# A change to a kernel

A Trainium2 kernel in raw Bass. Each change is traced through the code before it is run; then its result is given, and at the end why.

## The inputs

From the reference program:

~~~python
kernel_name = 'mk_prb_d1_jaxref_r8_275fd1'
~~~

The reference program's inputs, by name, type and shape:

~~~text
L0_attn_x: float32 [2, 1024, 128]
L0_attn_Wq: float32 [128, 1024]
L0_attn_Wk: float32 [128, 1024]
L0_attn_Wv: float32 [128, 1024]
L0_attn_Wproj: float32 [1024, 128]
L0_attn_q_rms_w: float32 [64]
L0_attn_k_rms_w: float32 [64]
L0_attn_omega: float32 [16]
L0_attn_u: float32 [16, 64]
L0_ffn_gate_weight: float32 [32, 128]
L0_ffn_gate_up_proj: float32 [32, 192, 128]
L0_ffn_down_proj: float32 [32, 128, 96]
~~~

## The kernel

This version passes the check below. Parts that the changes do not touch are left out, as marked.

~~~python
import concourse.bass as bass
from concourse import mybir
from contextlib import ExitStack
B, T, C = 2, 1024, 128
H, D = 16, 64
E, TOPK, CAP, F = 32, 8, 128, 96
P = 128
N = B * T
NT = N // P
TB = T // P
NPAIR = B * H // 2
ROW = C + E
NROWS = N + CAP
CH = 512
AUG = 64
MROW = 96
NEG = -1.0e30
K_ID, K_NP, K_SLOT, K_ONES, K_UM, K_SL, K_OWN = 0, 128, 129, 257, 385, 387, 419
K_END = K_OWN + CAP // 4
K_MR, K_MT, K_ALL = K_END, K_END + P, K_END + 2 * P
MAXC = []
for _ib in range(TB):
    _w = P * (_ib + 1)
    if _w > CH:
        MAXC += [(_ib, 0, CH, False), (_ib, CH, _w - CH, True)]
    else:
        MAXC += [(_ib, 0, _w, True)]
STC = []
for _c in range(2):
    for _jb in range(TB):
        _q0 = max(P * _jb, CH * _c)
        if _q0 < CH * (_c + 1):
            STC += [(_jb, _c, _q0, CH * (_c + 1) - _q0, _q0 == P * _jb)]
NC = len(STC)
HALF_DONE = max(i for i, _s in enumerate(STC) if _s[1] == 0)
LAG = 3
FIRST_MAX = (1, 3)
MAX_ROW = (9, 9)
SUMS = (10, 3)
VALUES = (9, 10)
PROJECT = (9, 10)
assert NC == len(MAXC) == 12
PREP = ["q0", "q1", "k0", "k1", "nq0", "nq1", "nk0", "nk1"]
USES = {
# ... lines 45 to 50 left out
N_PRO, N_FIRST, N_MID, N_LAST = (len(USES[k]) for k in ("PRO", "FIRST", "MID", "LAST"))
assert N_PRO % 2 == 0 and N_FIRST % 2 == 0 and N_MID % 2 == 0 and N_LAST % 2 == 0
def use(kind, s, name):
# ... lines 54 to 58 left out
    elif kind == "MID":
        base = (s - 1) * N_MID + (N_PRO + N_FIRST)
        half = (s - 1) * (N_MID // 2) + (N_PRO + N_FIRST) // 2
    else:
        base = N_PRO + N_FIRST + (NPAIR - 2) * N_MID
        if kind == "FIN":
            base += N_LAST
        half = base // 2
    return k % 2, base + k + 1, half + k // 2
def wait(eng, sem, value):
    if isinstance(value, int) and value <= 0:
        return
    eng.wait_ge(sem, value)
def layer(nc, x, w3, wproj, qw, kw, om, u, gwt, gup, dwn, cst, augq, out):
    f32, r32, bf16, u32 = mybir.dt.float32, mybir.dt.float32r, mybir.dt.bfloat16, mybir.dt.uint32
    ALU, ACT, AX = mybir.AluOpType, mybir.ActivationFunctionType, mybir.AxisListType
    ctx = ExitStack()
    with ctx:
        def sb(name, shape, dt=f32):
            return ctx.enter_context(nc.sbuf_tensor(name, shape, dt))
        def sem(name):
            return ctx.enter_context(nc.semaphore(name))
        table = nc.dram_tensor("token_table", [NROWS, ROW], f32).ap()
        total = nc.dram_tensor("residual_and_experts", [NROWS, C], f32).ap()
        K = sb("consts", [P, K_END])
# ... lines 84 to 86 left out
        blk_ones = K[:, K_ONES:K_ONES + P]
        head_of = K[:, K_UM:K_UM + 2]
        slopes = K[:, K_SL:K_SL + 2 * NPAIR]
        own_slot_no = K[:, K_OWN:K_OWN + CAP // 4]
        maskb = sb("mask_bf16", [P, 3 * P], bf16)
        ident_b, mask_qk, mask_kq = maskb[:, 0:P], maskb[:, P:2 * P], maskb[:, 2 * P:3 * P]
        qwk = sb("qk_norm_weights", [P, 3])
        omE = sb("minus_omega", [P, 3, 2 * NPAIR])
        uc = sb("u_columns", [P, 3, NPAIR])
        U2 = sb("u_pair", [P, 2])
        eps = sb("eps", [P, 2])
        gw = sb("router_weight", [P, E])
        PRT = sb("probs", [P, 4 * CH + CAP])
        PR = PRT[:, 0:4 * CH].rearrange("p (i w) -> p i w", w=CH)
        X = PRT[:, 0:N].rearrange("p (t c) -> p t c", c=C)
        ACC = sb("attn_out_T", [P, 4 * T])
        acc = ACC[:, 0:N]
        R = ACC[:, 3 * T:4 * T].rearrange("p (j r) -> p j r", r=P)
        xh, xl = sb("xn_hi", [P, N], r32), sb("xn_lo", [P, N], r32)
        wraw = sb("w_raw", [P, 3 * P])
        wh, wl = sb("w_hi", [P, 3 * P], r32), sb("w_lo", [P, 3 * P], r32)
        RAW = sb("qk", [P, 2, T])
        SQ = sb("qk_sq", [P, 2, T])
        LO = SQ
        HIT = sb("qk_hi", [P, N], r32)
        HI = HIT[:, :].rearrange("p (a t) -> p a t", a=2)
        GT = sb("gate_work", [P, 6, 2 * TB])
        QM, KM = ([sb(f"{n}{i}", [P, 2, T], r32) for i in range(2)] for n in ("QM", "KM"))
        XX = [sb(f"cross{i}", [P, 2, 2, T], r32) for i in range(2)]
        QX, KX = ([XX[i][:, k, :, :] for i in range(2)] for k in range(2))
        V = [sb(f"v{i}", [P, TB, 2, P]) for i in range(2)]
        mx = sb("row_max_halves", [P, 4, 2])
        mcol = sb("row_max", [P, TB])
        mrow = sb("minus_max_row", [TB, 2, P], r32)
        RLT = sb("inverse_sums", [P, T], r32)
        RL = RLT[0:D, :].bitcast(f32)
        Y = sb("y", [P, T])
        wp = sb("w_proj", [P, C])
        idxT = sb("slot_token", [P, E], u32)
        idxc = [sb(f"slot_token_pair{i}", [P, 2], u32) for i in range(2)]
        G = [sb(f"gathered{i}", [P, 2, ROW]) for i in range(2)]
        wgu = [sb(f"w_gate_up{i}", [P, 2, 2 * F]) for i in range(2)]
        wdn = [sb(f"w_down{i}", [F, 2, C]) for i in range(2)]
        XG = sb("gathered_T", [P, 2 * CAP])
        SGP = sb("silu_work", [P, 3, 2 * CAP])
        SG = SGP[0:F, :, :]
        YW = sb("expert_rows", [P, 2, C])
        xf = HIT[:, :].bitcast(f32)
        def inside(host, *sizes):
            at = [sum(sizes[:i]) for i in range(len(sizes) + 1)]
            return [host[:, at[i]:at[i + 1]] for i in range(len(sizes))]
        XW, ONES = inside(ACC, NT * ROW, CH)
        XW = XW.rearrange("p (t r) -> p t r", r=ROW)
        prob, repl, chosen = (m.rearrange("p (t e) -> p t e", e=E)
                              for m in inside(HIT[:, :].bitcast(f32), NT * E, NT * E, NT * E))
        CUM = PRT[:, :]
        masks, ZR = inside(Y, 2 * P, ROW)
        selr = Y[:, :].bitcast(bf16).rearrange("p (t g e) -> p t g e", g=4, e=E)
        rows, rows_f = RLT[0:MROW - AUG + 1, :], RLT[D:D + MROW - AUG + 1, :].bitcast(f32)
        stats = SGP[:, 0, 0:6 * NT].rearrange("p (t k) -> p t k", k=6)
        mv = SGP[:, 0, 6 * NT:8 * NT].rearrange("p (t k) -> p t k", k=2)
        rs = SGP[:, 0, 8 * NT:10 * NT].rearrange("p (k t) -> p k t", k=2)
        tops = SGP[:, 1, 0:NT * TOPK].rearrange("p (t k) -> p t k", k=TOPK)
        rsum = SGP[:, 2, 0:3 * NT].rearrange("p (k t) -> p k t", k=3)
        idx = SGP[:, 2, 3 * NT:3 * NT + E].bitcast(u32)
        res = RAW[:, :, :].rearrange("p a (t c) -> p (a t) c", c=C)
        fin = SQ[:, :, :].rearrange("p a (t c) -> p (a t) c", c=C)
        SM = ctx.enter_context(nc.psum_tensor("SM", [P, 2, CH], f32))
        ST = ctx.enter_context(nc.psum_tensor("ST", [P, 2, CH], f32))
        AV = ctx.enter_context(nc.psum_tensor("AV", [P, T], f32))
        XB = ctx.enter_context(nc.psum_tensor("XB", [P, 2, CH], f32))
        S = {n: sem(n) for n in (
            "const_in", "x_in", "w_in", "wp_in", "we_in", "gather_in", "table_out", "total_out", "out_out",
            "consts_ready", "mask_ready", "stats_ready", "ln_var", "ln_rstd", "xn_ready", "zero_ready",
            "xt_psum", "xt_copied", "xh_ready", "xl_ready", "logit_psum", "logit_done", "selr_ready",
            "selT_psum", "selT_done", "idx_ready", "rt", "rt_exp", "omega_exp", "u_sq",
            "u_psum", "u_ln", "u_ready", "rows_ready", "rows_in", "v_ones", "bias_zero", "acc_zero", "wts_ready",
            "eps_ready", "pool_steps", "sp_steps",
            "spare_ready", "spare_free0", "spare_free1",
            "w_hi_ready", "w_lo_ready", "raw_ready", "sq_ready", "rs_ready", "qk_ready", "hi_ready",
            "lo_q_ready", "lo_k_ready", "main_in", "cross_in", "v_ready", "u2_ready", "gl_ready",
            "gate_abs", "gate_exp", "gate_ln", "gs", "bias_ready", "bias_rows_0", "bias_rows_1",
            "max_scores", "max_taken", "max_ready", "mrow_ready", "mrow_in", "scores", "probs_ready",
            "pv_done", "sum_ln", "sum_inv", "y_ready", "proj_added",
            "idxc_ready", "xg_ready", "sg_exp", "sg", "h_ready", "yw_ready", "scatter_done", "final_ready", "res_in")}
        spare_free = [S["spare_free0"], S["spare_free1"]]
        block = ctx.enter_context(nc.Block())
        MAIN, CROSS = 4, 8
        def batch(s):
            return s // (H // 2)
        def pair(s):
            return s % (H // 2)
        @block.sync
        def _(sp):
            sp.dma_start(X[:, :, :], x.rearrange("(t p) c -> p t c", p=P)).then_inc(S["x_in"], 16)
            for dst, src in ((K[:, :], cst[:, 0:K_END]), (masks, cst[:, K_END:K_ALL]), (rows_f, augq),
                             (qwk[:, 0:1], qw), (qwk[:, 1:2], kw),
                             (omE[:, 0, :], om), (uc[:, 0, :], u), (gw[:, :], gwt)):
                sp.dma_start(dst, src).then_inc(S["const_in"], 16)
            def stand(value):
                if not isinstance(value, int):
                    sp.sem_inc(S["sp_steps"], 1)
            def load_w(s, wait_for):
                if wait_for is not None:
                    wait(sp, S["w_hi_ready"], wait_for)
                    wait(sp, S["w_lo_ready"], wait_for)
                sp.dma_start(wraw[:, :], w3[bass.ds(pair(s), 1), :, :].rearrange("a p n -> (a p) n")
                             ).then_inc(S["w_in"], 16)
            def spread(s, b):
                wait(sp, S["pv_done"], NC * (2 * s - 2))
                stand(s)
                for t in (0, 1):
                    sp.wait_ge(S["hi_ready"], 2 * s + t + 1)
                    main, cross = ((QM, QX), (KM, KX))[t]
                    for a in range(2):
# ... lines 202 to 211 left out
            def load_experts(s, b):
                if not isinstance(s, int) or s >= 2:
                    sp.wait_ge(S["yw_ready"], s - 1)
                sp.dma_start(wgu[b][:, :, :], gup[bass.ds(s, 1), :, :].rearrange("a p (e n) -> (a p) e n", e=2)
                             ).then_inc(S["we_in"], 16)
                sp.dma_start(wdn[b][:, :, :], dwn[bass.ds(s, 1), :, :].rearrange("a p (e n) -> (a p) e n", e=2)
                             ).then_inc(S["we_in"], 16)
# ... lines 219 to 235 left out
            def period(s, b, kind):
                if kind != "LAST":
                    load_w(s + 2, s + 2)
                load_experts(s, b)
                if kind != "LAST":
                    spread(s + 1, 1 - b)
                if kind != "FIRST":
                    _, ready, _ = use(kind, s, "pr1")
                    sp.wait_ge(S["spare_ready"], ready)
                sp.dma_start(wp[:, :], wproj[bass.ds(pair(s), 1), :, :].rearrange("a p n -> (a p) n")
                             ).then_inc(S["wp_in"], 16)
# ... lines 247 to 261 left out
        def _(pe):
            mm = nc.tensor.matmul
            def mm3(o, whi, wlo, xhi, xlo):
                mm(o, wlo, xhi, start=True, stop=False)
                mm(o, whi, xlo, start=False, stop=False)
                return mm(o, whi, xhi, start=False, stop=True)
            def spare(kind, s, name):
                bank, ready, earlier = use(kind, s, name)
                wait(pe, spare_free[bank], earlier)
                return XB[:, bank, :]
            def project(kind, s, name, bt):
                o = spare(kind, s, name)
                i, c = "qk".index(name[0]), int(name[1])
                w, tokens = slice(i * P, (i + 1) * P), slice(bt * T + c * CH, bt * T + (c + 1) * CH)
                mm3(o, wh[:, w], wl[:, w], xh[:, tokens], xl[:, tokens]).then_inc(S["spare_ready"], 1)
            def values(kind, s, name, bt):
                o = spare(kind, s, name)
                for j in range(4):
                    block = slice(bt * T + int(name[1]) * CH + j * P, bt * T + int(name[1]) * CH + (j + 1) * P)
                    last = mm3(o[:, j * P:(j + 1) * P], xh[:, block], xl[:, block], wh[:, 2 * P:], wl[:, 2 * P:])
                last.then_inc(S["spare_ready"], 1)
            def head_norm(kind, s, name):
                o = spare(kind, s, name)
                t, c = "qk".index(name[1]), int(name[2])
                mm(o, blk_ones, SQ[:, t, c * CH:(c + 1) * CH], start=True, stop=True).then_inc(S["spare_ready"], 1)
            def gate(kind, s):
                o = spare(kind, s, "gate")
                for j in range(TB):
                    last = mm(o[:, 2 * j:2 * j + 2], RAW[:, 1, j * P:(j + 1) * P], U2[:, :], start=True, stop=True)
                last.then_inc(S["spare_ready"], 1)
            def bias_rows(kind, s, name):
                o = spare(kind, s, name)
                c = int(name[3])
                for j in range(4):
                    last = nc.tensor.transpose(o[:, j * P:(j + 1) * P], R[:, 4 * c + j, :], ident)
                last.then_inc(S["spare_ready"], 1)
            def prep(kind, s, p, bt, step):
                if step == 1:
                    pe.wait_ge(S["w_hi_ready"], p + 1)
                    pe.wait_ge(S["w_lo_ready"], p + 1)
                    for n in ("q0", "q1"):
                        project(kind, s, n, bt)
                elif step == 3:
                    for n in ("k0", "k1"):
                        project(kind, s, n, bt)
                elif step == 5:
                    pe.wait_ge(S["sq_ready"], 2 * p + 1)
                    for n in ("nq0", "nq1"):
                        head_norm(kind, s, n)
                elif step == 7:
                    pe.wait_ge(S["sq_ready"], 2 * p + 2)
                    for n in ("nk0", "nk1"):
                        head_norm(kind, s, n)
                elif step == 10:
                    pe.wait_ge(S["qk_ready"], 2 * p + 2)
                    pe.wait_ge(S["u2_ready"], p + 1)
                    gate(kind, s)
            def prep_values(kind, s, p, bt, step):
                if step == 1:
                    pe.wait_ge(S["bias_ready"], p + 1)
                    for n in ("aug0", "aug1"):
                        bias_rows(kind, s, n)
                elif step in VALUES:
                    values(kind, s, f"v{VALUES.index(step)}", bt)
            def max_chunk(n, b, a, i):
                ib, j0, w, diag = MAXC[i]
                wait(pe, S["max_taken"], NC * n + i - 1)
                o = SM[:, i % 2, 0:w]
                last = mm(o, QM[b][0:MROW, a, ib * P:(ib + 1) * P], KM[b][0:MROW, a, j0:j0 + w],
                          start=True, stop=not diag)
                if diag:
                    last = mm(SM[:, i % 2, w - P:w], ident_b, mask_qk, start=False, stop=True)
                last.then_inc(S["max_scores"], 1)
            def max_row(kind, s, name, n):
                o = spare(kind, s, name)
                pe.wait_ge(S["max_ready"], n + 1)
                nc.tensor.transpose(o[0:TB, 0:P], mcol[:, :], ident).then_inc(S["spare_ready"], 1)
            def score_chunk(n, b, a, i):
                jb, c, q0, w, diag = STC[i]
                wait(pe, S["probs_ready"], NC * n + i - 1)
                o = ST[:, i % 2, 0:w]
                keys = slice(jb * P, (jb + 1) * P)
                mm(o, KX[b][:, a, keys], QX[b][:, a, q0:q0 + w], start=True, stop=False)
                last = mm(o, KM[b][0:MROW + 1, a, keys], QM[b][0:MROW + 1, a, q0:q0 + w], start=False, stop=not diag)
                if diag:
                    last = mm(ST[:, i % 2, 0:P], ident_b, mask_kq, start=False, stop=True)
                last.then_inc(S["scores"], 1)
            def moe_step(kind, s, b, step):
                if step == 2:
                    pe.wait_ge(S["gather_in"], 32 * (s + 1))
                    o = spare(kind, s, "mx")
                    for e in range(2):
                        last = nc.tensor.transpose(o[:, e * P:(e + 1) * P], G[b][:, e, 0:C], ident)
                    last.then_inc(S["spare_ready"], 1)
                elif step == 4:
                    pe.wait_ge(S["xg_ready"], s + 1)
                    pe.wait_ge(S["we_in"], 32 * (s + 1))
                    o = spare(kind, s, "mgu")
                    for gu in range(2):
                        for e in range(2):
                            at = gu * 2 * CAP + e * CAP
                            last = mm(o[0:F, at:at + CAP], wgu[b][:, e, gu * F:(gu + 1) * F],
                                      XG[:, e * CAP:(e + 1) * CAP], start=True, stop=True)
                    last.then_inc(S["spare_ready"], 1)
                elif step == 8:
                    pe.wait_ge(S["h_ready"], s + 1)
                    o = spare(kind, s, "meo")
                    for e in range(2):
                        last = mm(o[:, e * C:(e + 1) * C], SG[:, 2, e * CAP:(e + 1) * CAP], wdn[b][:, e, :],
                                  start=True, stop=True)
                    last.then_inc(S["spare_ready"], 1)
            def project_out(kind, s, p, halves):
                if 0 in halves:
                    pe.wait_ge(S["y_ready"], 4 * p + 4)
                    pe.wait_ge(S["wp_in"], 16 * (p + 1))
                for c in halves:
                    o = spare(kind, s, f"pr{c}")
                    mm(o, wp[:, :], Y[:, c * CH:(c + 1) * CH], start=True, stop=True).then_inc(S["spare_ready"], 1)
            pe.wait_ge(S["consts_ready"], 1)
            pe.wait_ge(S["u_sq"], 1)
            mm(AV[:, 0:NPAIR], blk_ones, uc[:, 1, :], start=True, stop=True).then_inc(S["u_psum"], 1)
            for g in range(4):
                pe.wait_ge(S["xn_ready"], g + 1)
# ... lines 385 to 388 left out
            for t in range(NT):
                if t % 4 == 0:
                    pe.wait_ge(S["xt_copied"], t // 4 + 1)
                last = mm(SM[:, 0, t * E:(t + 1) * E], xf[:, t * P:(t + 1) * P], gw[:, :], start=True, stop=True)
            last.then_inc(S["logit_psum"], 1)
            pe.wait_ge(S["xh_ready"], 4)
            pe.wait_ge(S["xl_ready"], 4)
            pe.wait_ge(S["u_ready"], 1)
            for step in range(NC):
                prep("PRO", 0, 0, 0, step)
                if step == 7:
                    pe.wait_ge(S["selr_ready"], 1)
                    pe.wait_ge(S["mask_ready"], 1)
                    for g in range(4):
                        o = (ST, SM)[g // 2][:, g % 2, :]
                        for j in range(4):
                            last = mm(o[:, j * P:(j + 1) * P],
                                      selr[:, 4 * g + j, :, :].rearrange("p g e -> p (g e)"), ident_b,
                                      start=True, stop=True)
                        last.then_inc(S["selT_psum"], 1)
            for step in range(VALUES[0]):
                prep_values("PRO", 0, 0, 0, step)
            pe.wait_ge(S["selT_done"], 4)
            def first_use(p, with_rows):
                pe.wait_ge(S["main_in"], 16 * MAIN * (p + 1))
                pe.wait_ge(S["bias_rows_0"], 2 * (p + 1))
                pe.wait_ge(S["bias_rows_1"], 2 * (p + 1))
                if with_rows:
                    pe.wait_ge(S["rows_in"], 16 * 8)
            first_use(0, True)
            for i in range(NC):
                max_chunk(0, 0, 0, i)
# ... lines 421 to 423 left out
            def values_product(n, b, a, k):
                jb, c, q0, w, _ = STC[k]
                if k == 0 and a == 0:
                    pe.wait_ge(S["v_ready"], n + 2)
                if jb == 0:
                    wait(pe, S["y_ready"], 2 * n - 1 + c)
                o = AV[:, q0:q0 + w]
                pe.wait_ge(S["probs_ready"], NC * n + k + 1)
                mm(o, V[b][:, jb, a, :], PR[:, k % 4, 0:w], start=(jb == 0), stop=(jb == 4 * c + 3)
                   ).then_inc(S["pv_done"], 1)
            def slot(s, b, a, kind, bt, nxt):
                n = 2 * s + a
                nb = b if a == 0 else 1 - b
                pe.wait_ge(S["mrow_in"], 16 * (n + 1))
                if a == 0:
                    pe.wait_ge(S["cross_in"], 16 * CROSS * (s + 1))
                first = FIRST_MAX[a]
                for i in range(NC):
                    score_chunk(n, b, a, i)
                    if nxt and first <= i < first + 6:
                        if i == first and a == 1:
                            first_use(s + 1, False)
                        max_chunk(n + 1, nb, 1 - a, 2 * (i - first))
                    if i >= LAG:
                        values_product(n, b, a, i - LAG)
                    elif not (kind == "FIRST" and a == 0):
                        values_product(n - 1, 1 - b if a == 0 else b, 1 - a, NC + i - LAG)
                    if nxt and first <= i < first + 6:
                        max_chunk(n + 1, nb, 1 - a, 2 * (i - first) + 1)
                    if i == MAX_ROW[a] and nxt:
                        max_row(kind, s, "ma" if a == 0 else "mb", n + 1)
                    if a == 0 and i in PROJECT and kind != "FIRST":
                        project_out(kind, s, s - 1, (PROJECT.index(i),))
# ... lines 457 to 462 left out
            def period(s, b, kind, bt):
                slot(s, b, 0, kind, bt, True)
                slot(s, b, 1, kind, bt, kind != "LAST")
            pe.wait_ge(S["v_ones"], 1)
# ... lines 467 to 485 left out
        def _(act):
            fn = nc.scalar.activation
            def taken(kind, s, name):
                bank, ready, _ = use(kind, s, name)
                act.wait_ge(S["spare_ready"], ready)
                return XB[:, bank, :], spare_free[bank]
            def split_weights(p):
                act.wait_ge(S["w_in"], 16 * (p + 1))
                fn(wh[:, :], wraw[:, :], ACT.Copy).then_inc(S["w_hi_ready"], 1)
            def prep(kind, s, p, pb, step):
                if step in (2, 4):
# ... lines 497 to 499 left out
                    for c in range(2):
# ... lines 501 to 503 left out
                        act.wait_ge(S["raw_ready"], 4 * p + 2 * t + c + 1)
                        act.sem_inc(free, 1)
                    fn(SQ[:, t, :], RAW[:, t, :], ACT.Square).then_inc(S["sq_ready"], 1)
                elif step in (6, 8):
# ... lines 508 to 519 left out
                elif step == 11:
                    act.wait_ge(S["gl_ready"], p + 1)
                    fn(GT[:, 1, :], GT[:, 0, :], ACT.Abs).then_inc(S["gate_abs"], 1)
                    act.wait_ge(S["gate_abs"], p + 1)
                    fn(GT[:, 2, :], GT[:, 1, :], ACT.Exp, scale=-1.0).then_inc(S["gate_exp"], 1)
                    act.wait_ge(S["gate_exp"], p + 1)
                    fn(GT[:, 1, :], GT[:, 2, :], ACT.Ln, bias=1.0).then_inc(S["gate_ln"], 1)
            def prep_values(kind, s, p, pb, step):
                if step == 1:
                    wait(act, S["pv_done"], NC * (2 * p - 2))
                    o, free = taken(kind, s, "aug0")
                    for a in range(2):
                        fn(KM[pb][AUG:AUG + 32, a, 0:CH], o[AUG + 32 * a:AUG + 32 * a + 32, :],
                           ACT.Copy).then_inc(S["bias_rows_0"], 1)
                    act.wait_ge(S["bias_rows_0"], 2 * p + 2)
                    act.sem_inc(free, 1)
                elif step - 1 in VALUES:
                    c = VALUES.index(step - 1)
# ... lines 538 to 540 left out
            def max_row(kind, s, name, n, b, a, par):
                o, free = taken(kind, s, name)
                wait(act, S["mrow_in"], 16 * (n - 1))
                fn(mrow[:, par, :], o[0:TB, 0:P], ACT.Copy, scale=-1.0).then_inc(S["mrow_ready"], 1)
                act.wait_ge(S["mrow_ready"], n + 1)
                act.sem_inc(free, 1)
                act.dma_start(QM[b][MROW:MROW + 1, a, :].rearrange("o (k q) -> o k q", q=P).bitcast(f32),
                              mrow[:, par, :].bitcast(f32)).then_inc(S["mrow_in"], 16)
            def inverse_sums(n, c):
                act.wait_ge(S["pv_done"], NC * n + (HALF_DONE + 1 if c == 0 else NC))
                wait(act, S["y_ready"], 2 * n - 1 + c)
                half = RL[:, c * CH:(c + 1) * CH]
                fn(half, AV[D:2 * D, c * CH:(c + 1) * CH], ACT.Ln).then_inc(S["sum_ln"], 1)
                act.wait_ge(S["sum_ln"], 2 * n + c + 1)
                fn(half, half, ACT.Exp, scale=-1.0).then_inc(S["sum_inv"], 1)
            def moe_step(kind, s, step):
                if step == 3:
                    o, free = taken(kind, s, "mx")
                    fn(XG[:, :], o[:, 0:2 * CAP], ACT.Copy).then_inc(S["xg_ready"], 1)
                    act.wait_ge(S["xg_ready"], s + 1)
                    act.sem_inc(free, 1)
                elif step == 5:
                    bank, ready, _ = use(kind, s, "mgu")
# ... lines 564 to 604 left out
            def slot(s, b, a, kind, nxt):
                n = 2 * s + a
                for i in range(NC):
# ... lines 608 to 611 left out
                    if i == MAX_ROW[a] and nxt:
                        nb = b if a == 0 else 1 - b
                        max_row(kind, s, "ma" if a == 0 else "mb", n + 1, nb, 1 - a, 1 - a)
                    if i == SUMS[1] and not (kind == "FIRST" and a == 0):
                        inverse_sums(n - 1, 1)
                    if i == SUMS[0]:
# ... lines 618 to 624 left out
            def period(s, b, kind):
                slot(s, b, 0, kind, True)
                slot(s, b, 1, kind, kind != "LAST")
            period(0, 0, "FIRST")
# ... lines 629 to 634 left out
        def _(dve):
            v = nc.vector
            def taken(kind, s, name):
                bank, ready, _ = use(kind, s, name)
                dve.wait_ge(S["spare_ready"], ready)
                return XB[:, bank, :], spare_free[bank]
            def diag(row0):
                return bass.AP(ACC[:, :].tensor, 3 * T + AUG + row0, [[4 * T, P], [P + 1, TB], [32, 2]])
            def gate_bias(p):
                def step(k):
                    return GS * p + k
                GS = 4
                dve.wait_ge(S["gate_ln"], p + 1)
                v.scalar_tensor_tensor(GT[:, 3, :], GT[:, 0, :], 0.0, GT[:, 1, :], op0=ALU.max, op1=ALU.add
                                       ).then_inc(S["gs"], 1)
                dve.wait_ge(S["gs"], step(1))
                v.tensor_tensor(GT[:, 4, :].rearrange("p (j a) -> p j a", a=2),
                                GT[:, 3, :].rearrange("p (j a) -> p j a", a=2),
                                omE[:, 0, bass.ds(2 * p, 2)].unsqueeze(1).to_broadcast([P, TB, 2]), ALU.mult
                                ).then_inc(S["gs"], 1)
                dve.wait_ge(S["gs"], step(2))
                g3 = GT[:, 4, :].rearrange("p (j a) -> p j a", a=2)
                j3 = GT[:, 5, :].rearrange("p (j a) -> p j a", a=2)
                v.tensor_scalar(GT[:, 5, :], GT[:, 4, :], neg_p, None, ALU.mult).then_inc(S["gs"], 1)
                v.tensor_copy(diag(0).bitcast(r32), g3)
                dve.wait_ge(S["gs"], step(3))
                Rv = R[:, :, AUG:AUG + 64].rearrange("p j (a r) -> p j a r", a=2)
                v.tensor_copy(Rv[:, :, :, 16].bitcast(r32), j3).then_inc(S["gs"], 1)
                dve.wait_ge(S["gs"], step(4))
                v.tensor_tensor(diag(8), g3, diag(0), ALU.subtract)
                v.tensor_tensor(Rv[:, :, :, 17], j3, Rv[:, :, :, 16], ALU.subtract).then_inc(S["bias_ready"], 1)
            def split_weights(p):
                dve.wait_ge(S["w_hi_ready"], p + 1)
                v.tensor_tensor(wl[:, :], wraw[:, :], wh[:, :].bitcast(f32), ALU.subtract
                                ).then_inc(S["w_lo_ready"], 1)
            def prep(kind, s, p, pb, step):
                if step == 0:
                    v.tensor_scalar(U2[:, :], head_of, uc[:, 0, bass.ds(p, 1)], None, ALU.mult
                                    ).then_inc(S["u2_ready"], 1)
                elif step in (7, 9):
                    t = (step - 7) // 2
                    dve.wait_ge(S["rs_ready"], 2 * p + t + 1)
                    v.scalar_tensor_tensor(RAW[:, t, :], RAW[:, t, :], qwk[:, 2 - t:3 - t], SQ[:, t, :],
                                           op0=ALU.mult, op1=ALU.mult).then_inc(S["qk_ready"], 1)
                elif step == 10:
                    o, free = taken(kind, s, "gate")
                    v.tensor_copy(GT[:, 0, :], o[:, 0:2 * TB]).then_inc(S["gl_ready"], 1)
                    dve.wait_ge(S["gl_ready"], p + 1)
                    dve.sem_inc(free, 1)
            def prep_values(kind, s, p, pb, step):
                if step == 1:
                    wait(dve, S["pv_done"], NC * (2 * p - 2))
                    o, free = taken(kind, s, "aug1")
                    for a in range(2):
                        v.tensor_copy(KM[pb][AUG:AUG + 32, a, CH:T], o[AUG + 32 * a:AUG + 32 * a + 32, :]
                                      ).then_inc(S["bias_rows_1"], 1)
                    dve.wait_ge(S["bias_rows_1"], 2 * p + 2)
                    dve.sem_inc(free, 1)
                elif step - 1 in VALUES:
                    c = VALUES.index(step - 1)
                    o, free = taken(kind, s, f"v{c}")
                    v.tensor_copy(V[pb][:, 4 * c:4 * c + 4, :, 0:D], o.rearrange("p (j a d) -> p j a d", j=4, a=2)
                                  ).then_inc(S["v_ready"], 1)
                    dve.wait_ge(S["v_ready"], 2 * p + c + 1)
                    dve.sem_inc(free, 1)
                    if c == 1:
                        split_weights(p + 1)
            def max_chunk(n, i):
                ib, j0, w, _ = MAXC[i]
                dve.wait_ge(S["max_scores"], NC * n + i + 1)
                o = mcol[:, ib:ib + 1] if ib < 4 else mx[:, ib - 4, j0 // CH:j0 // CH + 1]
                if i == 0:
                    wait(dve, S["mrow_ready"], n)
                last = v.tensor_reduce(o, SM[:, i % 2, 0:w], axis=AX.X, op=ALU.max).then_inc(S["max_taken"], 1)
                if i == NC - 1:
                    dve.wait_ge(S["max_taken"], NC * (n + 1))
                    v.tensor_tensor(mcol[:, 4:8], mx[:, :, 0], mx[:, :, 1], ALU.max).then_inc(S["max_ready"], 1)
            def normalise(n, a, p, c):
                dve.wait_ge(S["sum_inv"], 2 * n + c + 1)
                if a == 0:
                    wait(dve, S["proj_added"], 2 * p)
                half = slice(c * CH, (c + 1) * CH)
                v.tensor_tensor(Y[D * a:D * a + D, half], AV[0:D, half], RL[:, half], ALU.mult
                                ).then_inc(S["y_ready"], 1)
            def add_projection(kind, s, p, halves):
                for c in halves:
                    o, free = taken(kind, s, f"pr{c}")
                    dst = acc[:, bass.ds(batch(p) * T + c * CH, CH)]
                    v.tensor_tensor(dst, o, dst, ALU.add).then_inc(S["proj_added"], 1)
                    dve.wait_ge(S["proj_added"], 2 * p + c + 1)
                    dve.sem_inc(free, 1)
            def moe_step(kind, s, b, step):
                if step == 6:
                    bank, ready, _ = use(kind, s, "mgu")
                    up = XB[0:F, bank, 2 * CAP:4 * CAP]
                    gt = XB[0:F, bank, 0:2 * CAP]
                    dve.wait_ge(S["sg_exp"], 3 * s + 3)
                    v.tensor_tensor(SG[:, 1, :], gt, SG[:, 0, :], ALU.mult).then_inc(S["sg"], 1)
                    dve.wait_ge(S["sg"], s + 1)
                    v.tensor_tensor(SG[:, 2, :], up, SG[:, 1, :], ALU.mult).then_inc(S["h_ready"], 1)
                    dve.wait_ge(S["h_ready"], s + 1)
                    dve.sem_inc(spare_free[bank], 1)
                elif step == 8:
                    o, free = taken(kind, s, "meo")
                    wait(dve, S["scatter_done"], 32 * s)
                    for e in range(2):
                        last = v.tensor_scalar(YW[:, e, :], o[:, e * C:(e + 1) * C],
                                               G[b][:, e, bass.ds(2 * s + (C + e), 1)], None, ALU.mult)
                    last.then_inc(S["yw_ready"], 1)
                    dve.wait_ge(S["yw_ready"], s + 1)
                    dve.sem_inc(free, 1)
            count = [0]
            def rt(ins):
                count[0] += 1
                ins.then_inc(S["rt"], 1)
                dve.wait_ge(S["rt"], count[0])
            dve.wait_ge(S["x_in"], 16)
            for t in range(NT):
                v.bn_stats(stats[:, t, :], X[:, t, :]).then_inc(S["stats_ready"], 1)
            dve.wait_ge(S["stats_ready"], NT)
            for t in range(NT):
                v.bn_aggr(mv[:, t, :], stats[:, t, :]).then_inc(S["ln_var"], 1)
            dve.wait_ge(S["const_in"], 16 * 8)
            v.tensor_copy(maskb[:, 0:P], ident)
            v.tensor_copy(maskb[:, P:3 * P], masks).then_inc(S["mask_ready"], 1)
            rt(v.tensor_tensor(uc[:, 1, :], uc[:, 0, :], uc[:, 0, :], ALU.mult))
            dve.sem_inc(S["u_sq"], 1)
            dve.sem_inc(S["consts_ready"], 1)
            rt(v.tensor_scalar(qwk[:, 2:3], qwk[:, 0:1], 0.125, None, ALU.mult))
            dve.wait_ge(S["ln_rstd"], 2)
            dve.wait_ge(S["ln_var"], NT)
            for t in range(NT):
                last = v.tensor_scalar(XW[:, t, 0:C], X[:, t, :], mv[:, t, 0:1], rs[:, 1, t:t + 1],
                                       ALU.subtract, ALU.mult)
                if t % 4 == 3:
                    last.then_inc(S["xn_ready"], 1)
            dve.wait_ge(S["u_psum"], 1)
            v.tensor_scalar(uc[:, 1, :], AV[:, 0:NPAIR], float(D), 1e-12, ALU.mult, ALU.max).then_inc(S["u_ln"], 1)
            for g in range(4):
                dve.wait_ge(S["xt_psum"], g + 1)
                v.tensor_copy(xf[:, g * CH:(g + 1) * CH], ST[:, g % 2, :]).then_inc(S["xt_copied"], 1)
            dve.wait_ge(S["u_ln"], 3)
            rt(v.tensor_scalar(uc[:, 1, :], uc[:, 1, :], 0.125, None, ALU.mult))
            v.tensor_tensor(uc[:, 0, :], uc[:, 0, :], uc[:, 1, :], ALU.mult).then_inc(S["u_ready"], 1)
            dve.wait_ge(S["u_ready"], 1)
            dve.wait_ge(S["omega_exp"], 3)
            rt(v.scalar_tensor_tensor(omE[:, 2, :], omE[:, 0, :], 0.0, omE[:, 1, :], op0=ALU.max, op1=ALU.add))
            rt(v.tensor_tensor(omE[:, 0, :], omE[:, 2, :], slopes, ALU.mult))
            split_weights(0)
            for g in range(4):
                dve.wait_ge(S["xh_ready"], g + 1)
                v.tensor_tensor(xl[:, g * CH:(g + 1) * CH], xf[:, g * CH:(g + 1) * CH],
                                xh[:, g * CH:(g + 1) * CH].bitcast(f32), ALU.subtract).then_inc(S["xl_ready"], 1)
            dve.wait_ge(S["logit_psum"], 1)
            lg = SM[:, 0, :].rearrange("p (t e) -> p t e", e=E)
            rt(v.tensor_reduce(rsum[:, 0, :], lg, axis=AX.X, op=ALU.max))
            v.tensor_tensor(chosen, lg, rsum[:, 0, :].unsqueeze(2).to_broadcast([P, NT, E]), ALU.subtract
                            ).then_inc(S["rt_exp"], 1)
            def choose():
# ... lines 794 to 796 left out
                for t in range(NT):
                    v.max(tops[:, t, :], prob[:, t, :]).then_inc(S["logit_done"], 1)
                dve.wait_ge(S["logit_done"], NT)
                for t in range(NT):
# ... lines 801 to 806 left out
            def weights():
                rt(v.tensor_tensor(repl, prob, chosen, ALU.mult))
                rt(v.tensor_reduce(rsum[:, 1, :], repl, axis=AX.X, op=ALU.add))
                rt(v.reciprocal(rsum[:, 2, :], rsum[:, 1, :]))
                v.tensor_tensor(XW[:, :, C:ROW], repl, rsum[:, 2, :].unsqueeze(2).to_broadcast([P, NT, E]), ALU.mult
                                ).then_inc(S["wts_ready"], 1)
            def counts():
                v.tensor_copy(CUM[:, N:N + CAP], slot_no)
                rt(v.memset(ONES, 1.0))
                for g in range(4):
                    dve.wait_ge(S["selT_psum"], g + 1)
                    v.tensor_tensor_scan(CUM[:, g * CH:(g + 1) * CH], ONES, (ST, SM)[g // 2][:, g % 2, :],
                                         0.0 if g == 0 else CUM[:, g * CH - 1:g * CH],
                                         ALU.mult, ALU.add).then_inc(S["selT_done"], 1)
                    dve.wait_ge(S["selT_done"], g + 1)
            def find_slots(h):
                last = v.max_index(idx[:, 8 * h:8 * h + 8], own_slot_no[:, 8 * h:8 * h + 8], CUM)
                if h == 3:
                    rt(last)
                    v.transpose(idxT[:, :], idx[:, :]).then_inc(S["idx_ready"], 1)
# ... lines 827 to 847 left out
            def slot(s, b, a, kind, nxt):
                n = 2 * s + a
                first = FIRST_MAX[a]
                for i in range(NC):
                    if a == 1 and i == 0 and kind != "LAST":
                        gate_bias(s + 1)
                    if nxt and first <= i < first + 6:
                        max_chunk(n + 1, 2 * (i - first))
                        max_chunk(n + 1, 2 * (i - first) + 1)
                    if i == SUMS[1] + 1 and not (kind == "FIRST" and a == 0):
                        normalise(n - 1, 1 - a, s - 1 if a == 0 else s, 1)
                    if a == 0 and kind != "LAST":
                        prep(kind, s, s + 1, 1 - b, i)
# ... lines 861 to 868 left out
            def period(s, b, kind):
                slot(s, b, 0, kind, True)
                slot(s, b, 1, kind, kind != "LAST")
            period(0, 0, "FIRST")
# ... lines 873 to 880 left out
            for g in range(4):
                o, free = taken("FIN", 0, f"ft{g}")
                v.tensor_tensor(fin[:, 4 * g:4 * g + 4, :], o.rearrange("p (t c) -> p t c", c=C),
                                res[:, 4 * g:4 * g + 4, :], ALU.add).then_inc(S["final_ready"], 1)
                dve.wait_ge(S["final_ready"], g + 1)
                dve.sem_inc(free, 1)
        @block.gpsimd
        def _(pool):
            g_ = nc.gpsimd
            def stand(value):
                if not isinstance(value, int):
                    pool.sem_inc(S["pool_steps"], 1)
            g_.memset(ZR[:, :], 0.0).then_inc(S["zero_ready"], 1)
            g_.memset(eps[:, :], 1e-5).then_inc(S["eps_ready"], 2)
# ... lines 895 to 901 left out
            def split(p):
                for t, done in ((0, S["lo_q_ready"]), (1, S["lo_k_ready"])):
                    pool.wait_ge(S["hi_ready"], 2 * p + t + 1)
                    stand(p)
                    g_.tensor_tensor(LO[:, t, :], RAW[:, t, :], HI[:, t, :].bitcast(f32), ALU.subtract
                                     ).then_inc(done, 1)
            def gather(s, b):
                if not isinstance(s, int) or s >= 2:
                    pool.wait_ge(S["yw_ready"], s - 1)
                    stand(s)
                g_.tensor_copy(idxc[b][:, :], idxT[:, bass.ds(2 * s, 2)]).then_inc(S["idxc_ready"], 1)
                pool.wait_ge(S["idxc_ready"], s + 1)
                stand(s)
                for e in range(2):
                    g_.indirect_dma_start(out=G[b][:, e, :], out_offset=None, in_=table,
                                          in_offset=bass.IndirectOffsetOnAxis(ap=idxc[b][:, e:e + 1], axis=0)
                                          ).then_inc(S["gather_in"], 16)
                pool.wait_ge(S["gather_in"], 32 * (s + 1))
                stand(s)
            def scatter(s, b):
                pool.wait_ge(S["yw_ready"], s + 1)
                stand(s)
                for e in range(2):
                    g_.indirect_dma_start(out=total,
                                          out_offset=bass.IndirectOffsetOnAxis(ap=idxc[b][:, e:e + 1], axis=0),
                                          in_=YW[:, e, :], in_offset=None, compute_op=ALU.add
                                          ).then_inc(S["scatter_done"], 16)
                    pool.wait_ge(S["scatter_done"], 32 * s + 16 * (e + 1))
                    stand(s)
            split(0)
            pool.wait_ge(S["idx_ready"], 1)
# ... lines 933 to 936 left out
            def period(s, b, kind):
                if kind != "LAST":
                    split(s + 1)
                scatter(s, b)
                if kind != "LAST":
                    gather(s + 1, 1 - b)
# ... lines 943 to 947 left out
_INPUTS = ("x", "w3", "wproj", "qw", "kw", "om", "u", "gwt", "gup", "dwn", "cst", "augq")
def _constants(np):
# ... lines 950 to 958 left out
    k[:, K_SL:K_SL + 2 * NPAIR] = -np.tile(2.0 ** (-8.0 * (np.arange(H) + 1) / H), B)[None, :]
# ... lines 960 to 967 left out
def kernel(L0_attn_x, L0_attn_Wq, L0_attn_Wk, L0_attn_Wv, L0_attn_Wproj, L0_attn_q_rms_w, L0_attn_k_rms_w,
# ... lines 969 to 972 left out
    def pairs(w):
        return np.asarray(w).reshape(C, H // 2, 2 * D).transpose(1, 0, 2)
    cst, augq = _constants(np)
    arrays = {
# ... lines 977 to 979 left out
        "qw": np.tile(np.asarray(L0_attn_q_rms_w), 2)[:, None],
        "kw": np.tile(np.asarray(L0_attn_k_rms_w), 2)[:, None],
        "om": np.broadcast_to(np.tile(np.asarray(L0_attn_omega), B)[None, :], (P, 2 * NPAIR)),
        "u": np.tile(np.asarray(L0_attn_u).reshape(H // 2, 2 * D).T, (1, B)),
# ... lines 984 to 992 left out
    ins = [nc.dram_tensor(f"in_{k}", arrays[k].shape, mybir.dt.from_np(arrays[k].dtype), kind="ExternalInput").ap()
           for k in _INPUTS]
    out = nc.dram_tensor("out", (N, C), mybir.dt.float32, kind="ExternalOutput").ap()
# ... lines 996 to 999 left out
~~~

## The check

Each version is built for the chip and then run in the instruction-level simulator with its race detector on. The run must end, and the outputs must be finite and agree with the reference within bounds. A version can fail by a data race, a semaphore race, a deadlock, NaN or inf, wrong values, a read of memory that it has not written, or a refusal by the build. The simulator fills memory that was never written with NaN and refuses most reads of bytes that still belong to an earlier tile.

## Change 1, to the kernel above

~~~diff
--- before.py
+++ after.py
@@ -117,6 +117,8 @@
         V = [sb(f"v{i}", [P, TB, 2, P]) for i in range(2)]
         mx = sb("row_max_halves", [P, 4, 2])
         mcol = sb("row_max", [P, TB])
+        causal = sb("causal_of_max", [P, CH])
+        biased = sb("causal_scores", [P, 2, CH], bf16)
         mrow = sb("minus_max_row", [TB, 2, P], r32)
         RLT = sb("inverse_sums", [P, T], r32)
         RL = RLT[0:D, :].bitcast(f32)
@@ -165,7 +167,7 @@
             "spare_ready", "spare_free0", "spare_free1",
             "w_hi_ready", "w_lo_ready", "raw_ready", "sq_ready", "rs_ready", "qk_ready", "hi_ready",
             "lo_q_ready", "lo_k_ready", "main_in", "cross_in", "v_ready", "u2_ready", "gl_ready",
-            "gate_abs", "gate_exp", "gate_ln", "gs", "bias_ready", "bias_rows_0", "bias_rows_1",
+            "gate_abs", "gate_exp", "gate_ln", "gs", "causal_ready", "dve_steps", "bias_ready", "bias_rows_0", "bias_rows_1",
             "max_scores", "max_taken", "max_ready", "mrow_ready", "mrow_in", "scores", "probs_ready",
             "pv_done", "sum_ln", "sum_inv", "y_ready", "proj_added",
             "idxc_ready", "xg_ready", "sg_exp", "sg", "h_ready", "yw_ready", "scatter_done", "final_ready", "res_in")}
@@ -328,9 +330,7 @@
                 wait(pe, S["max_taken"], NC * n + i - 1)
                 o = SM[:, i % 2, 0:w]
                 last = mm(o, QM[b][0:MROW, a, ib * P:(ib + 1) * P], KM[b][0:MROW, a, j0:j0 + w],
-                          start=True, stop=not diag)
-                if diag:
-                    last = mm(SM[:, i % 2, w - P:w], ident_b, mask_qk, start=False, stop=True)
+                          start=True, stop=True)
                 last.then_inc(S["max_scores"], 1)
             def max_row(kind, s, name, n):
                 o = spare(kind, s, name)
@@ -699,13 +699,21 @@
                     dve.sem_inc(free, 1)
                     if c == 1:
                         split_weights(p + 1)
+            def stand(value):
+                if not isinstance(value, int):
+                    dve.sem_inc(S["dve_steps"], 1)
             def max_chunk(n, i):
-                ib, j0, w, _ = MAXC[i]
+                ib, j0, w, diag = MAXC[i]
                 dve.wait_ge(S["max_scores"], NC * n + i + 1)
                 o = mcol[:, ib:ib + 1] if ib < 4 else mx[:, ib - 4, j0 // CH:j0 // CH + 1]
                 if i == 0:
                     wait(dve, S["mrow_ready"], n)
-                last = v.tensor_reduce(o, SM[:, i % 2, 0:w], axis=AX.X, op=ALU.max).then_inc(S["max_taken"], 1)
+                if diag:
+                    stand(n)
+                    v.tensor_tensor_reduce(biased[:, i % 2, 0:w], SM[:, i % 2, 0:w], causal[:, CH - w:CH], 1.0, NEG,
+                                           ALU.add, ALU.max, o).then_inc(S["max_taken"], 1)
+                else:
+                    v.tensor_reduce(o, SM[:, i % 2, 0:w], axis=AX.X, op=ALU.max).then_inc(S["max_taken"], 1)
                 if i == NC - 1:
                     dve.wait_ge(S["max_taken"], NC * (n + 1))
                     v.tensor_tensor(mcol[:, 4:8], mx[:, :, 0], mx[:, :, 1], ALU.max).then_inc(S["max_ready"], 1)
@@ -757,6 +765,9 @@
             dve.wait_ge(S["const_in"], 16 * 8)
             v.tensor_copy(maskb[:, 0:P], ident)
             v.tensor_copy(maskb[:, P:3 * P], masks).then_inc(S["mask_ready"], 1)
+            v.memset(causal[:, 0:CH - P], 0.0)
+            v.tensor_copy(causal[:, CH - P:CH], masks[:, 0:P]).then_inc(S["causal_ready"], 1)
+            dve.wait_ge(S["causal_ready"], 1)
             rt(v.tensor_tensor(uc[:, 1, :], uc[:, 0, :], uc[:, 0, :], ALU.mult))
             dve.sem_inc(S["u_sq"], 1)
             dve.sem_inc(S["consts_ready"], 1)
~~~

### Trace

1. The hunks in order.
 - SBUF: `causal` [128, 512] f32 and `biased` [128, 2, 512] bf16 are added.
 - Semaphores: `causal_ready` and `dve_steps` are added.
 - TensorE `max_chunk`: the `ident_b, mask_qk` matmul into `SM[:, i % 2, w - P:w]` is removed, and `stop=True` is always set.
 - VectorE `max_chunk`: diagonal chunks use `tensor_tensor_reduce` from SM bank i % 2 plus `causal[:, CH - w:CH]` into `biased[:, i % 2, 0:w]`, with the max into `o`. `stand(n)` precedes it. Other chunks keep `tensor_reduce`.
 - VectorE prologue: `causal` is filled by a memset and a copy of `masks[:, 0:P]`, followed by a wait on `causal_ready`.

2. Space. Growth is 512·4 + 2·512·2 = 4096 bytes per partition. The largest printed tensors are QM and KM 32768, XX 32768, ACC 16384, xh and xl 16384, V 16384, PRT 8704, and RAW, SQ and HIT 8192 each. With the small ones the printed allocations come to 179000 bytes, so the new figure is 183096. The Trainium skill's SBUF page gives about 208 KiB usable, so roughly 29 KiB remains. The two new semaphores join a list of under a hundred, against the 256 on the core, of which some are reserved.

3. Does the mask still land on the right columns? `MAXC` is (0,0,128,T), (1,0,256,T), (2,0,384,T), (3,0,512,T), (4,0,512,F), (4,512,128,T), and so on to (7,512,512,T). In every diagonal chunk the last 128 columns are the diagonal block. `causal[:, CH-w:CH]` has w columns: w−128 zeros, then the mask. For w = 128 the slice is 384:512, mask only; for w = 512 it is 0:512. The removed product gave ident.T @ mask_qk = mask_qk, and `maskb[:, P:2P]` was copied from `masks[:, 0:P]`, the source of the new copy. Orientation and columns agree.

4. Who writes `causal` before its first read? `memset(causal[:, 0:CH - P])` covers 0:384 and the copy covers 384:512, so all 512 columns are written. Both run on VectorE, whose queue is strict FIFO, and `dve.wait_ge(S["causal_ready"], 1)` waits for the copy. The memset carries no increment of its own. Between it and the first max chunk lie many VectorE instructions that are waited on, beginning with the copy; the pipeline cannot still hold it.

5. Is `masks` intact when read? It lies in `Y[:, 0:256]`. The load is covered by `wait_ge(S["const_in"], 16 * 8)`, since eight DMAs each add 16 and only the total is awaited. `ZR` occupies Y from column 256, so the GpSimd memset does not overlap. `selr` reuses Y through `choose`, whose body is partly left out, but it is called later on VectorE than the `causal_ready` wait. No overwrite comes earlier.

6. Removing the second matmul: does the SM group still start and end correctly? The remaining matmul has `start=True, stop=True`, overwrites columns 0:w and carries the `max_scores` increment itself. VectorE reads only 0:w. The removed block contained no wait. Each chunk still gives one increment, so 12 per n remains.

7. SM bank reuse. TensorE chunk i waits `max_taken >= 12n + i - 1`. For n = 0, i = 2 that is 1, so chunk 0's read has finished. For n = 1, i = 0 it is 11, so chunks 0 to 10 of n = 0 are done; chunk 11 uses the other bank. Each VectorE branch increments `max_taken` once, on the instruction that reads the bank. No two engines meet in a bank.

8. Can two writes to one `biased` half overlap? Diagonal i values are 0, 1, 2, 3, 5, 7, 9, 11. For i = 5, `max_scores >= 12n + 6` implies TensorE passed `max_taken >= 12n + 4`, so chunk 3, the previous user of half 1, has completed. For i = 11 the same chain gives `max_taken >= 12n + 10`, so chunk 9 is complete. Across n, chunk 0 follows 12n + 11 completions, beyond chunk 2; chunk 1 follows 12(n+1), beyond chunk 11. Nothing reads `biased`. The banks' ordering carries over to the scratch halves.

9. Is the accumulator output ordered with its readers? `o` is `mcol[:, ib]` for ib < 4, else `mx[:, ib-4, 1]` on diagonal chunks. At i = 11 `dve.wait_ge(S["max_taken"], NC * (n + 1))` precedes the combining max. The next n overwrites `mcol` only after `mrow_ready >= n`, which follows the transpose of the old `mcol` and hence its `max_ready`. The skill's VectorE page says an accumulator op is two instructions, main and accumulator read. The increment belongs to the whole call here; nothing printed shows it firing before the read. A small doubt stays.

10. Operand rules. The inputs are one PSUM and one SBUF tensor, within the limit of one PSUM input per VectorE instruction. The bf16 output goes to SBUF, so PSUM's 4-byte write rule does not apply. `o` is f32, [128, 1]. All operands start at partition 0. The argument order, with 1.0 as scale and `NEG` as initial value, cannot be checked from the printed text. A max into f32 is not a low-precision sum.

11. Values. Masked entries become about −1e30, finite in f32 and bf16. `NEG` as the initial value is below any real score, and every row has its own diagonal key. If the max were taken after bf16 rounding, it would shift all of a row's exponents by one small amount, which cancels between numerator and sum; scores are scaled by 0.125 after normalisation. No output change beyond rounding follows.

12. Do `stand(n)` and the semaphores bring a race or a hang? `dve_steps` is only incremented, by VectorE, and never awaited. `causal_ready` has one increment and one wait on the same engine, the increment being earlier in the queue. For integer n `stand` does nothing; for a register n it places a `sem_inc` between the wait and the reduce, as GpSimd's `stand` does. Wait counts elsewhere are unchanged.

13. Weighing. Coverage, alignment, bank order and counts all close. The riskiest new access is the repeated write of `biased[:, i % 2]`, closed by `wait(pe, S["max_taken"], NC * n + i - 1)` through `max_scores`. What remains is the builder's acceptance of the fused reduce and its accumulator timing. The forecast is a pass.

Verdict before the run: it passes the check (chance of passing: 81 in 100).

### Result

The version passed the check. It also gave the right result on a Trainium2 chip.

## Why change 1 passed

A near version failed with a data race:

~~~text
RaceCondition: Single-core race (core 0)
WRITE(causal_scores) without proper synchronization with prior op WRITE(causal_scores) which is DVE instruction #133, but this WRITE is only synchronized with DVE instructions through #131.
[cut]
~~~

From that version to this one:

~~~diff
--- before.py
+++ after.py
@@ -119,5 +119,5 @@
         mcol = sb("row_max", [P, TB])
         causal = sb("causal_of_max", [P, CH])
-        biased = sb("causal_scores", [P, CH], bf16)
+        biased = sb("causal_scores", [P, 2, CH], bf16)
         mrow = sb("minus_max_row", [TB, 2, P], r32)
         RLT = sb("inverse_sums", [P, T], r32)
@@ -711,5 +711,5 @@
                 if diag:
                     stand(n)
-                    v.tensor_tensor_reduce(biased[:, 0:w], SM[:, i % 2, 0:w], causal[:, CH - w:CH], 1.0, NEG,
+                    v.tensor_tensor_reduce(biased[:, i % 2, 0:w], SM[:, i % 2, 0:w], causal[:, CH - w:CH], 1.0, NEG,
                                            ALU.add, ALU.max, o).then_inc(S["max_taken"], 1)
                 else:
~~~

The place nearest to breaking is the scratch output that every diagonal chunk writes, `biased[:, i % 2, 0:w]`. Nothing printed reads it, so only write after write matters.

TensorE issues chunk i after `wait(pe, S["max_taken"], NC * n + i - 1)`, and VectorE then waits for `max_scores`. This proves VectorE chunks 0 to i−2 complete, not chunk i−1. With `[P, 2, CH]`, chunk i's last same-half user is i−2 or older: for i = 5, `max_taken` has reached 12n + 4, so chunk 3 is done. Across n, chunk 11's own wait for `NC * (n + 1)` covers everything.

The near version has one `[P, CH]` scratch. Diagonal chunks 0, 1, 2, 3 are adjacent, so 0→1, 1→2 and 2→3 lack that proof. Its message fits: the prior write is #133, synchronisation reaches only #131. The pair is likely one of these three; the message does not name the chunks.

The deciding rule comes from the message: program order on VectorE does not satisfy the checker for two writes to the same bytes. The Trainium skill's VectorE page says the DRAIN is not a data-visibility fence, but measures stale reads, not this write pair. The near version on a chip: not run.

The trace in hindsight. Step 8 decided it: it lists diagonal chunks 0, 1, 2, 3, 5, 7, 9, 11 and proves the previous user of each half complete. Step 13 names that same access and line. One clause of step 11 is inexact: the 0.125 is not applied to the scores after normalisation, but is folded into `qwk[:, 2:3]`, which multiplies q in the same instruction as `SQ[:, t, :]`, before any score is formed; the forecast did not rest on it. Recounted: the printed tensors in step 2 do sum to 179000 bytes, and 183096 after the change.

The pass settles, for the simulator, step 9's accumulator timing and step 10's argument order; the correct chip result supports both there. Step 5 leaned on `choose` and step 11 on `_constants` for the mask values, both partly left out. Step 11's rounding argument was conditional; the run does not show whether the max is taken before rounding.

To carry over. When a fused VectorE reduce gains a scratch output, check that each write to it is proved complete, by a semaphore chain or an explicit drain, before the next write to the same bytes. A chain that lags by two chunks, as here, covers two alternating halves but not one shared buffer.
